# A change to a kernel

A Trainium2 kernel in Tile. Each change is traced through the code before it is run; then its result is given, and at the end why.

## The inputs

From the reference program:

~~~python
kernel_name = 'mk_gnn_resnorm_d1_gnn_r16_466f2a'
~~~

The reference program's inputs, by name, type and shape:

~~~text
x: float32 [3125, 128]
src: int32 [100000]
dst: int32 [100000]
edge_type_5: int32 [100000]
L0_gnn_W_Q: float32 [5, 8, 128, 16]
L0_gnn_W_K: float32 [5, 8, 128, 16]
L0_gnn_W_V: float32 [5, 8, 128, 16]
L0_gnn_attn_bias: float32 [5, 8]
L0_gnn_out_proj_w: float32 [128, 128]
L0_gnn_out_proj_b: float32 [128]
L0_gnn_ln_gamma: float32 [128]
L0_gnn_ln_beta: float32 [128]
~~~

## The kernel

This version passes the check below. Parts that the changes do not touch are left out, as marked.

~~~python
from contextlib import ExitStack
import concourse.bass as bass
import concourse.tile as tile
from concourse import mybir
from concourse._compat import with_exitstack
from concourse.masks import make_identity
F32 = mybir.dt.float32
BF16 = mybir.dt.bfloat16
I32 = mybir.dt.int32
AF = mybir.ActivationFunctionType
ALU = mybir.AluOpType
AX = mybir.AxisListType
PSUM = bass.MemoryType.PSUM
DRAM = bass.MemoryType.DRAM
P = 128
N = 3125
NT = 25
NP = NT * P
R = 5
HEADS = 8
HD = 16
H = 128
E = 100000
C = 782
EP = P * C
NROW = R * NP
QW = H + HEADS
KVW = 2 * H
SW = H + 2 * HEADS
J = 34
NG = C // J
LN_EPS = 1e-5
BIG = 1e30
NEG4 = -4e9
GE = 512
T = GE // P
NGR = -(-E // GE)
HG = 99
HR = NGR - HG
G3 = 3
STEPS = [G3] * ((NGR - 4) // G3) + [2, 2]
NST = len(STEPS)
G0 = [sum(STEPS[:k]) for k in range(NST + 1)]
AT = [(k, i) for k in range(NST) for i in range(STEPS[k])]
WN = 25
WR = WN * R
RH = 3
QN = 8
QR = QN * R
NTILE = -(-E // P)
LANES = R * HEADS
L3 = G3 * LANES
SEG = 64
WIDE = GE + 2 * SEG
MW = WIDE + 1
PADS = GE - SEG - (E - (NGR - 1) * GE) + (2 * HG - NGR) * (GE - SEG)
PW = H + HEADS
FAR = 4000
AHEAD = 3
KVB = 6
KVA = 3
SHUT = -(2.0 ** 126)
# ... lines 63 to 79 left out
):
    nc = tc.nc
    flag = ctx.enter_context(tc.tile_pool(name="flag", bufs=1))
    n_bad_i = flag.tile([1, 1], I32, name="n_bad_i")
# ... lines 84 to 89 left out
    with tc.If(n_bad > 0):
        general_path(
            tc, x, src, dst, edge_type, w_q, w_k, w_v, attn_bias, out_w, out_b, gamma, beta, out
        )
assert G0[-1] == NGR
def slack(b):
    n = min(P * b, N)
    e = E * n / N
    return int(5.0 * max(e * (1 - e / E), 0.0) ** 0.5) + 16 if 0 < n < N else 0
def full_at(b):
    last = P * E // N * (b + 1) + slack(b + 1)
    return -(-min(E, last) // GE) - 1 if b < NT - 1 else NGR - 1
def block_of(g):
    return min(
        b for b in range(NT)
        if b == NT - 1 or P * E // N * (b + 1) - slack(b + 1) >= min(E, (g + 1) * GE)
    )
def windowed_path(
    tc, n_bad_i, x, src, dst, edge_type, w_q, w_k, w_v, attn_bias, out_w, out_b, gamma, beta, out
):
    nc = tc.nc
    ctx = ExitStack()
    const = ctx.enter_context(tc.tile_pool(name="const", bufs=1))
    dram = ctx.enter_context(tc.tile_pool(name="dram", bufs=1, space=DRAM))
    kv_d = dram.tile([((NT - 1) * P + 64) * R, KVW], F32, name="kv_d")
    q_d = dram.tile([NP * R * 3, H], BF16, name="q_d")
    key_d = dram.tile([NGR, GE], BF16, name="key_d")
    msk_d = dram.tile([NGR, MW], BF16, name="msk_d")
    def keep(name, shape, dt=F32):
        return const.tile(shape, dt, name=name)
    idx = keep("idx", [P, T, NGR], I32)
    nkey = keep("nkey", [P, T, NGR])
    over = keep("over", [P, NGR, R])
# ... lines 123 to 132 left out
    def kv_tile(i):
        pool = ctx.enter_context(tc.tile_pool(name=f"kvp{i}", bufs=1))
        return pool.tile([P, T * G3, KVW], F32, name=f"kv{i}")
    early = [kv_tile(i) for i in range(KVA)]
    pre = ExitStack()
    load = pre.enter_context(tc.tile_pool(name="load", bufs=1))
    pps = pre.enter_context(tc.tile_pool(name="pps", bufs=1, space=PSUM))
    work = pre.enter_context(tc.tile_pool(name="work", bufs=2))
# ... lines 141 to 143 left out
    xn = keep("xn", [P, NT, H])
    nc.vector.memset(xn[:, NT - 1, :], 0.0)
    fr = load.tile([1, NGR * T], I32, name="fr")
    nc.vector.memset(fr[:, NTILE:], 0)
    wn = load.tile([2 * R * HEADS, H * HD], F32, name="wn")
    wnq = load.tile([R * HEADS, H * HD], F32, name="wnq")
    def load_x(c0, c1):
        nc.sync.dma_start(
            xn[:, c0:c1, :], x[c0 * P : c1 * P].rearrange("(i p) h -> p i h", p=P)
        )
# ... lines 154 to 168 left out
    def load_rows(name, a, pad):
        t = load.tile([HG, 2, GE], I32, name=name)
        nc.vector.memset(t[:, 1, :], pad)
        nc.sync.dma_start(t[:, 0, :], a[: HG * GE].rearrange("(g i) -> g i", i=GE))
        nc.sync.dma_start(
            t[: HR - 1, 1, :], a[HG * GE : (NGR - 1) * GE].rearrange("(g i) -> g i", i=GE)
        )
        rest = E - (NGR - 1) * GE
        nc.gpsimd.dma_start(
            t[HR - 1 : HR, 1, :rest], a[(NGR - 1) * GE :].rearrange("(g i) -> g i", g=1)
        )
        return t
    mid = SEG + 1
    dst_w = load.tile([HG, 2, mid + GE + SEG], I32, name="dst_w")
    nc.vector.memset(dst_w[:, 1, :], FAR)
    nc.vector.memset(dst_w[:, 0, :mid], -1)
    def rows_of(first, n):
        return bass.AP(
            tensor=dst.tensor, offset=dst.offset + first * GE - mid, ap=[[GE, n], [1, mid + GE + SEG]]
        )
# ... lines 189 to 193 left out
    rest = E - (NGR - 1) * GE
# ... lines 195 to 205 left out
    lr = load.tile([1, NGR], I32, name="lr")
# ... lines 207 to 212 left out
    base = load.tile([HG, 2], I32, name="base")
    def iota(name, pattern, n, base=0, mult=0, dt=F32, pool=const):
        t = pool.tile([P, n], dt, name=name)
        nc.gpsimd.iota(
            t, pattern=pattern, base=base, channel_multiplier=mult,
            allow_small_or_imprecise_dtypes=True,
        )
        return t
# ... lines 221 to 234 left out
    lo = load.tile([1, NGR], F32, name="lo")
    hi = load.tile([1, NGR], F32, name="hi")
# ... lines 237 to 244 left out
    def turn(b):
        tp = pps.tile([P, P], F32, name="tp", tag="tr", bufs=2)
        nc.tensor.transpose(tp, xn[:, b, :], ident)
        xT = work.tile([P, P], F32, name="xT", bufs=6)
        (nc.scalar.copy if b in (1, 3) else nc.vector.tensor_copy)(xT, tp)
        return xT
    xT = {b: turn(b) for b in range(4)}
    wkv = load.tile([P, R, 2, H], F32, name="wkv")
    kv_to = wkv.rearrange("h r s (k d) -> h s r k d", d=HD)
    q_to = wq.rearrange("h r (k d) -> h r k d", d=HD)
    for n, d0 in enumerate(range(0, HD, 4)):
        wp = pps.tile([P, 4, 2, R, HEADS], F32, name="wp", tag="pr", bufs=4)
# ... lines 257 to 265 left out
    def query_weights(d0):
        wp = pps.tile([P, 8, R, HEADS], F32, name="wpq", tag="wp", bufs=2)
        for d in range(8):
            nc.tensor.transpose(
                wp[:, d].rearrange("h r k -> h (r k)"), wnq[:, d0 + d :: HD],
                ident[: R * HEADS, : R * HEADS],
            )
        nc.scalar.copy(q_to[:, :, :, d0 : d0 + 8], wp.rearrange("h d r k -> h r k d"))
    frf = load.tile([1, NGR], F32, name="frf")
    gap = load.tile([P, NGR], F32, name="gap")
    def begins():
        nc.vector.tensor_copy(frf, fr[:, ::T])
        nc.vector.tensor_copy(first, fr[:, ::T])
        nc.vector.tensor_scalar_mul(first15, fr, float(R * 3))
        fp = pps.tile([P, NGR], F32, name="fp", tag="tr", bufs=2)
        nc.tensor.matmul(fp, ones[0:1, :], frf, start=True, stop=True)
        firsts = load.tile([P, NGR], F32, name="firsts")
        nc.vector.tensor_copy(firsts, fp)
        nc.vector.memset(gap[:, 0:1], 0.0)
        nc.vector.tensor_tensor(
            gap[:, 1:], firsts[:, 1:], firsts[:, : NGR - 1], op=ALU.subtract
        )
    def spills():
        nc.vector.scalar_tensor_tensor(
            gap[:, 1:], gap[:, 1:], float(R), nkey[:, T - 1, : NGR - 1],
            op0=ALU.mult, op1=ALU.add,
        )
        nc.vector.tensor_tensor(
            over,
            gap[:, :, None].to_broadcast([P, NGR, R]),
            nrel[:, None, :].to_broadcast([P, NGR, R]),
            op=ALU.is_equal,
        )
    row_in = keep("row_in", [P, 1])
    gather_heads = keep("gather_heads", [P, G3, HEADS])
    def lanes():
        third = load.tile([P, 2], I32, name="third")
# ... lines 303 to 315 left out
    def table(b, xT):
        n_ = P if b < NT - 1 else 64
        kvs = work.tile([P, R * 2, H], F32, name="kvs", bufs=3)
        wf = wkv.rearrange("h r s c -> h (r s) c")
        for n, (c0, c1) in enumerate(((0, 4), (4, 8), (8, 10))):
            pr = pps.tile([P, 4, H], F32, name="pr", tag="pr", bufs=4)
# ... lines 322 to 332 left out
    kvrow = load.tile([HG, 2, GE], F32, name="kvrow")
    keyr = load.tile([HG, 2, GE], F32, name="keyr")
    near = load.tile([HG, 2, T], F32, name="near")
    typr = load.tile([HG, 2, GE], F32, name="typr")
    def keys_a():
        nc.vector.tensor_copy(base, dst_r[:, :, 0])
        basef = load.tile([HG, 2], F32, name="basef")
        nc.vector.tensor_copy(basef, base)
        for s in range(2):
            nc.vector.tensor_scalar(
                keyr[:, s, :], dst_r[:, s, :], basef[:, s : s + 1], float(R),
                op0=ALU.subtract, op1=ALU.mult,
            )
        nc.vector.tensor_copy(near, keyr[:, :, ::P])
    def to_rows(rows, t):
        nc.scalar.dma_start(rows[:HG, :], t[:, 0])
        for p0, p1 in ((0, HR - 1), (HR - 1, HR)):
            nc.scalar.dma_start(rows[HG + p0 : HG + p1, :], t[p0:p1, 1])
    def keys_b():
        nc.vector.tensor_tensor(keyr, keyr, typ_r, op=ALU.add)
        keyb = load.tile([HG, 2, GE], BF16, name="keyb")
        nc.vector.tensor_tensor(
            keyb.rearrange("g s (t i) -> g (s t) i", i=P),
            keyr.rearrange("g s (t i) -> g (s t) i", i=P),
            near.rearrange("g s t -> g (s t)")[:, :, None].to_broadcast([HG, 2 * T, P]),
            op=ALU.subtract,
        )
        to_rows(key_d, keyb)
    def keys_c():
        nc.vector.scalar_tensor_tensor(
            kvrow.rearrange("g s i -> g (s i)"), src_r.rearrange("g s i -> g (s i)"), float(R),
            typ_r.rearrange("g s i -> g (s i)"), op0=ALU.mult, op1=ALU.add,
        )
        nc.scalar.copy(typr, typ_r)
    msk = load.tile([HG, 2, MW], BF16, name="msk")
    def masks_a():
        nc.vector.memset(msk[:, :, WIDE:], -BIG)
        nc.vector.tensor_tensor(
            msk[:, :, :WIDE], dst_w[:, :, :WIDE], dst_w[:, :, 1 : WIDE + 1], op=ALU.not_equal
        )
    def masks_b():
        nc.vector.tensor_scalar_mul(msk[:, :, :WIDE], msk[:, :, :WIDE], -BIG)
        to_rows(msk_d, msk)
    def along(a, s, put):
        ep = pps.tile([P, T, HG], F32, name="ep", tag="wp", bufs=2)
        for t in range(T):
            nc.tensor.transpose(ep[:, t, :], a[:, s, t * P : (t + 1) * P], ident[:HG, :HG])
        n = HR if s else HG
        put(ep[:, :, :n], slice(s * HG, s * HG + n), n)
    def put_idx(ep, g, n):
        nc.vector.tensor_copy(idx[:, :, g], ep)
    def put_key(ep, g, n):
        nc.scalar.mul(nkey[:, :, g], ep, -1.0)
    def turn_types(s):
        ep = pps.tile([P, T, HG], F32, name="ep", tag="wp", bufs=2)
        for t in range(T):
            nc.tensor.transpose(ep[:, t, :], typr[:, s, t * P : (t + 1) * P], ident[:HG, :HG])
        return ep
    def put_typ(ep, s, r):
        done, g0, n = 0, s * HG, HR if s else HG
        while done < n:
            k0 = AT[g0 + done][0]
            i = STEPS[k0]
            m = min(sum(c == i for c in STEPS[k0:]), (n - done) // i)
            nc.vector.tensor_scalar(
                shut[:, k0 : k0 + m, r, : T * i].rearrange("p k (t i) -> p k t i", i=i),
                ep[:, :, done : done + m * i].rearrange("p t (k i) -> p k t i", i=i),
                float(r), SHUT, op0=ALU.not_equal, op1=ALU.mult,
            )
            done += m * i
    def sorted_rows():
        srt = load.tile([HG, 2, GE], BF16, name="srt")
        nc.vector.tensor_tensor(
            srt[:, :, : GE - 1], dst_r[:, :, : GE - 1], dst_r[:, :, 1:], op=ALU.is_gt
        )
        nc.vector.tensor_reduce(vio[:HG, 0:1], srt[:, :, : GE - 1], AX.XY, ALU.add)
    def short_rows():
        lng = load.tile([HG, 2, GE - SEG], BF16, name="lng")
        nc.vector.tensor_tensor(
            lng, dst_r[:, :, : GE - SEG], dst_r[:, :, SEG:], op=ALU.is_equal
        )
        nc.vector.tensor_reduce(vio[:HG, 1:2], lng, AX.XY, ALU.add)
    def sorted_ends():
        lrf = load.tile([1, 2, NGR], F32, name="lrf")
# ... lines 417 to 430 left out
    def short_tiles():
        spans = load.tile([HG, 2, T], F32, name="spans")
# ... lines 433 to 439 left out
        last = load.tile([1, 1], F32, name="last")
# ... lines 441 to 446 left out
    def checks():
        vp = pps.tile([P, 8], F32, name="vp", tag="tr", bufs=2)
        nc.tensor.matmul(vp, ones, vio, start=True, stop=True)
        nc.vector.tensor_reduce(vio[:, 0:1], vp, AX.X, ALU.add)
        nc.vector.tensor_scalar_add(n_bad_i, vio[0:1, 0:1], -float(PADS + 1))
    typ_ep = {}
    def types(s, rs):
        def run():
            if s not in typ_ep:
                typ_ep[s] = turn_types(s)
            for r in rs:
                put_typ(typ_ep[s], s, r)
        return run
# ... lines 460 to 489 left out
    def store_rows(b, q3):
        nc.sync.dma_start(
            q_d[b * P * R * 3 : (b + 1) * P * R * 3, :].rearrange("(p c) h -> p (c h)", c=3 * R),
            q3.rearrange("p r s h -> p (r s h)"),
        )
    first_q = 4
    tps, xts, prs = [], [], []
    for b in range(first_q):
        tp = pps.tile([P, P], F32, name="tp", tag="tr", bufs=2)
        nc.tensor.transpose(tp, xn[:, b, :], ident)
        xt = work.tile([P, P], F32, name="xT", bufs=6)
        nc.scalar.copy(xt, tp)
        q3 = work.tile([P, R, 3, H], BF16, name="q3", bufs=3)
        for c0, c1 in ((0, RH), (RH, R)):
            n_ = c1 - c0
            pr = pps.tile([P, 4, H], F32, name="pr", tag="pr", bufs=4)
            nc.tensor.matmul(pr[:, :n_], xt, wq[:, c0:c1, :], start=True, stop=True)
            nc.scalar.copy(q3[:, c0:c1, 0, :], pr[:, :n_])
            rem = work.tile([P, RH, H], F32, name="rem", bufs=2)
# ... lines 509 to 523 left out
    ow = load.tile([P, H], F32, name="ow")
# ... lines 525 to 532 left out
    op_ = pps.tile([P, P], F32, name="op_", tag="tr", bufs=2)
# ... lines 534 to 536 left out
    ps = ctx.enter_context(tc.tile_pool(name="ps", bufs=1, space=PSUM))
    kvs_ = early + [kv_tile(i) for i in range(KVA, KVB)]
    flow = ctx.enter_context(tc.tile_pool(name="flow", bufs=2))
    live = {}
    def groups(k):
        return range(G0[k], G0[k + 1]) if 0 <= k < NST else ()
    def starts(table, a, b, engine):
        _, at = nc.values_load_multi_w_load_instructions(
            table[0:1, a:b],
            engines=[engine],
            min_val=0,
            max_val=(N - 1) * (R * 3 if table is first15 else 1),
            skip_runtime_bounds_check_because="destinations are nodes",
        )
        return at
    SPE, ACTE = mybir.EngineType.SP, mybir.EngineType.Activation
    def gather(k):
        kv, n = kvs_[k % KVB], len(groups(k))
        for i, g in enumerate(groups(k)):
            for t in range(-(-min(GE, E - g * GE) // P)):
                nc.gpsimd.indirect_dma_start(
                    out=kv[:, t * n + i, :], out_offset=None, in_=kv_d[:, :],
                    in_offset=bass.IndirectOffsetOnAxis(ap=idx[:, t, g : g + 1], axis=0),
                )
    def turn_q(b):
        tp = ps.tile([P, P], F32, name="tp", tag="fin")
        nc.tensor.transpose(tp, xn[:, b, :], ident)
        live["tp", b] = tp
    def turned(b):
        live["xT", b] = xT = flow.tile([P, P], F32, name="xTq", bufs=1)
        nc.scalar.copy(xT, live.pop(("tp", b)))
    def queries(b, c0, c1):
        if c0 == 0:
            live["q3", b] = flow.tile([P, R, 3, H], BF16, name="q3", bufs=1)
        pr = ps.tile([P, c1 - c0, H], F32, name="prq", tag="fin")
        nc.tensor.matmul(pr, live["xT", b], wq[:, c0:c1, :], start=True, stop=True)
        live["pr", b, c0] = pr, live["q3", b][:, c0:c1], c1 - c0
    def first_part(b, c0):
        pr, q3, n = live["pr", b, c0]
        nc.scalar.copy(q3[:, :, 0, :], pr)
    def remainder(b, c0):
        pr, q3, n = live.pop(("pr", b, c0))
        nc.vector.tensor_tensor(pr, pr, q3[:, :, 0, :], op=ALU.subtract)
        live["rem", b, c0] = pr, q3
    def second_part(b, c0):
        rem, q3 = live["rem", b, c0]
        nc.scalar.copy(q3[:, :, 1, :], rem)
    def third_part(b, c0):
        rem, q3 = live.pop(("rem", b, c0))
        nc.vector.tensor_tensor(q3[:, :, 2, :], rem, q3[:, :, 1, :], op=ALU.subtract)
    def store_q(b):
        live.pop(("xT", b))
        store_rows(b, live.pop(("q3", b)))
    def fetch(k):
        gs = groups(k)
        n = len(gs)
        kt = flow.tile([3 * QR, G3, GE], BF16, name="kt", bufs=2)
# ... lines 594 to 597 left out
        qw = flow.tile([3 * QR, T * G3, H], BF16, name="qw", bufs=3)
# ... lines 599 to 602 left out
    def fetch_masks(k):
        n = len(groups(k))
        live["mk", k] = mk = flow.tile([L3, MW], BF16, name="mk", bufs=3)
        rows = msk_d[G0[k] : G0[k] + n]
        nc.sync.dma_start(
            mk[: n * LANES, :],
            bass.AP(tensor=rows.tensor, offset=rows.offset, ap=[[MW, n], [0, LANES], [1, MW]]),
        )
    def spot(k):
        n = len(groups(k))
        hot = flow.tile([3 * QR, G3, GE], BF16, name="hot", bufs=2)
        nc.vector.tensor_scalar(
            hot[:, :n], live.pop(("kt", k))[:, :n], row_in[: 3 * QR], None, op0=ALU.is_equal
        )
        live["hot", k] = hot
    def spread_q(k):
        hot, qw, n = live.pop(("hot", k)), live.pop(("qw", k)), len(groups(k))
        live["qe", k] = qe = ps.tile([P, T * G3, H], F32, name="qe")
        for i in range(n):
            for t in range(T):
                nc.tensor.matmul(
                    qe[:, t * n + i, :], hot[:, i, t * P : (t + 1) * P], qw[:, t * n + i, :],
                    start=True, stop=True,
                )
    def heads(a):
        return a.rearrange("p g (k d) -> p g k d", d=HD)
    def products(k):
        n = T * len(groups(k))
        kv, qe = kvs_[k % KVB], live.pop(("qe", k))
        live["prod", k] = prod = flow.tile([P, T * G3, H], F32, name="prod", bufs=1)
        nc.vector.tensor_tensor(prod[:, :n], kv[:, :n, :H], qe[:, :n], op=ALU.mult)
    def lanes_of(k):
        if ("lx", k) not in live:
            live["lx", k] = flow.tile([P, T * (G3 + 1), R, HEADS], F32, name="lx", bufs=3)
        return live["lx", k]
    def near(a, k, p, i):
        q = slice(p, p + SEG)
        nc.vector.tensor_tensor(
            a,
            live["lg", k][q, i : i + 1, :].to_broadcast([SEG, R, HEADS]),
            shut[q, k, :, i : i + 1].to_broadcast([SEG, R, HEADS]),
            op=ALU.add,
        )
    def logits(k):
        n = len(groups(k))
        lg = ps.tile([P, T * G3 * HEADS], F32, name="lg", tag="small")
        lg = live["lg", k] = lg[:, : T * n * HEADS].rearrange("p (t k) -> p t k", k=HEADS)
        nc.vector.tensor_reduce(lg, heads(live.pop(("prod", k))[:, : T * n]), AX.X, ALU.add)
        if k:
            near(lanes_of(k - 1)[:SEG, len(groups(k - 1)) + 1], k, 0, 0)
        else:
            nc.vector.memset(lanes_of(0)[P - SEG :, (T - 1) * (G3 + 1)], 0.0)
        lx = lanes_of(k)
        nc.vector.tensor_tensor(
            lx.rearrange("p (t j) r k -> p t j r k", t=T)[:, :, 1 : n + 1],
            lg[:, :, None, :].to_broadcast([P, T * n, R, HEADS]).rearrange(
                "p (t i) r k -> p t i r k", t=T
            ),
            shut[:, k, :, : T * n].rearrange("p r n -> p n r")[:, :, :, None].to_broadcast(
                [P, T * n, R, HEADS]
            ).rearrange("p (t i) r k -> p t i r k", t=T),
            op=ALU.add,
        )
        del live["lg", k]
    def pass_on(k):
        n = len(groups(k))
        if k + 1 < NST:
            nc.scalar.copy(
                lanes_of(k + 1)[P - SEG :, (T - 1) * (G3 + 1)],
                live["lx", k][P - SEG :, (T - 1) * (G3 + 1) + n],
            )
        else:
            nc.vector.memset(live["lx", k][:SEG, n + 1], 0.0)
    def turned_lanes(k, c, p, w, j):
        n = len(groups(k))
        nc.tensor.transpose(
            live["lt", k][: n * LANES, c : c + w],
            live["lx", k][p : p + w, j : j + n].rearrange("p g r k -> p (g r k)"),
            ident[p : p + w, p : p + w],
        )
    def turn_logits(k):
        live["lt", k] = ps.tile([L3, 4 * GE // 2], F32, name="lt")
        for t in range(T):
            turned_lanes(k, 2 * SEG + t * P, 0, P, t * (G3 + 1) + 1)
        turned_lanes(k, SEG, P - SEG, SEG, (T - 1) * (G3 + 1))
    def turn_next(k):
        turned_lanes(k, 2 * SEG + GE, 0, SEG, 2)
        del live["lx", k]
    def keep_logits(k):
        n = len(groups(k)) * LANES
        ls = flow.tile([L3, GE], F32, name="ls", bufs=3)
        nc.scalar.copy(ls[:n], live["lt", k][:n, 2 * SEG : 2 * SEG + GE])
        live["ls", k] = ls
    def scans(k):
        n = len(groups(k)) * LANES
        mk, lt = live.pop(("mk", k)), live["lt", k][:n, SEG : SEG + WIDE]
        nc.vector.tensor_tensor_scan(
            lt, mk[:n, :WIDE], lt, -BIG, op0=ALU.add, op1=ALU.max
        )
        nc.vector.tensor_tensor_scan(
            lt[:, ::-1], mk[:n, WIDE:0:-1], lt[:, ::-1], -BIG, op0=ALU.add, op1=ALU.max
        )
    def less_max(k):
        n = len(groups(k)) * LANES
        lt, ls = live.pop(("lt", k)), live["ls", k]
        nc.vector.scalar_tensor_tensor(
            ls[:n], lt[:n, 2 * SEG : 2 * SEG + GE], floor[:n], ls[:n],
            op0=ALU.max, op1=ALU.subtract,
        )
    def exps(k):
        n = len(groups(k)) * LANES
        ls = live["ls", k]
        nc.scalar.activation(ls[:n], ls[:n], AF.Exp, scale=-0.25)
    def turn_exps(k):
        n = len(groups(k))
        ls = live.pop(("ls", k))
        ex = ps.tile([P, T * G3, HEADS], F32, name="ex", tag="small")[:, : T * n]
        for t in range(T):
            nc.tensor.matmul(
                ex[:, t * n : (t + 1) * n], ls[: n * LANES, t * P : (t + 1) * P],
                gather_heads[: n * LANES, :n], start=True, stop=True,
            )
        live["ex", k] = ex
    def weights(k):
        n = T * len(groups(k))
        wv = flow.tile([P, T * G3, PW], F32, name="wv")
        nc.scalar.copy(wv[:, :n, H:], live["ex", k])
        live["wv", k] = wv
    def weigh(k):
        n = T * len(groups(k))
        wv, kv, ex = live["wv", k], kvs_[k % KVB], live.pop(("ex", k))
        nc.vector.tensor_tensor(
            heads(wv[:, :n, :H]), heads(kv[:, :n, H:]),
            ex[:, :, :, None].to_broadcast([P, n, HEADS, HD]), op=ALU.mult,
        )
    def places(g):
        at = flow.tile([P, T, WR], F32, name="at", bufs=5)
        for t in range(T):
            nc.scalar.activation(
                at[:, t, :], row_at[:, :WR], AF.Abs, bias=nkey[:, t, g : g + 1], scale=1.0
            )
        nc.scalar.activation(at, at, AF.Relu, bias=1.0, scale=-1.0)
        live["at", g] = at
    def sums(g):
        k, i = AT[g]
        n = len(groups(k))
        if i == 0:
            live["both", k] = ps.tile([P, G3 * (PW + HEADS)], F32, name="both")
        pp = total(k)[:, i]
        at, wv = live.pop(("at", g)), live["wv", k]
        for t in range(T):
            if g and t == T - 1:
                last, j = AT[g - 1]
                nc.tensor.matmul(
                    pp[:R], over[:, g, :], live["wv", last][:, t * len(groups(last)) + j, :],
                    start=False, stop=False,
                )
            nc.tensor.matmul(
                pp[:WR], at[:, t, :], wv[:, t * n + i, :], start=(t == 0), stop=(t == T - 1)
            )
        if i == 0:
            live.pop(("wv", k - 1), None)
    def total(k):
        return live["both", k][:, : G3 * PW].rearrange("p (g c) -> p g c", g=G3)
    def norm(k):
        n, pp = len(groups(k)), total(k)
        tot = live["both", k][:, G3 * PW :].rearrange("p (g c) -> p g c", g=G3)[:WR, :n]
        nc.vector.tensor_scalar_add(tot, pp[:WR, :n, H:PW], 1e-12)
        den = flow.tile([WR, G3, HEADS], F32, name="den", bufs=1)[:, :n]
        nc.vector.reciprocal(den, tot)
        o5 = flow.tile([WR, G3, H], F32, name="o5")
        nc.vector.tensor_tensor(
            o5[:, :n].rearrange("p g (k d) -> p g k d", d=HD),
            pp[:WR, :n, :H].rearrange("p g (k d) -> p g k d", d=HD),
            den[:, :, :, None].to_broadcast([WR, n, HEADS, HD]),
            op=ALU.mult,
        )
        live["o5", k] = o5
        live.pop(("both", k))
    def relations(k):
        o5 = live.pop(("o5", k))
        live["nodes", k] = nodes = ps.tile([P, G3, WN], F32, name="nodes", tag="fin")
        for i, g in enumerate(groups(k)):
            nc.tensor.matmul(nodes[:, i], o5[:, i], rsum[:WR], start=True, stop=True)
    def by_node(k):
        for i, f in enumerate(starts(first, G0[k], G0[k + 1], ACTE)):
            nc.scalar.copy(oT[:, bass.ds(f, WN)], live["nodes", k][:, i])
    def project(b):
        n = min(P, N - b * P)
        pj = ps.tile([P, H], F32, name="pj", tag="fin")
        nc.tensor.matmul(pj[:n], oT[:, b * P : b * P + n], out_wT, start=True, stop=False)
        nc.tensor.matmul(pj[:n], ones[0:1, :n], lift, start=False, stop=True)
        live["pj", b] = pj
    def pair():
        return flow.tile([P, 2, nc.vector.BN_AGGR_DIM], F32, name="mv", bufs=4)
    def moments(mv, h, n):
        stats = flow.tile([P, nc.vector.BN_STATS_DIM], F32, name="stats")
        nc.vector.bn_stats(stats[:n], h)
        nc.vector.bn_aggr(mv[:n], stats[:n])
    def residual(b):
        n = min(P, N - b * P)
        if ("mv", b) not in live:
            live["mv", b] = pair()
            nc.vector.memset(live["mv", b], 0.0)
        xb = xn[:, b, :]
        nc.vector.tensor_tensor(xb[:n], xb[:n], beta_t[:n], op=ALU.add)
        h = flow.tile([P, H], F32, name="h", bufs=3)
        nc.vector.tensor_tensor(h[:n], live.pop(("pj", b))[:n], xb[:n], op=ALU.add)
        moments(live["mv", b][:, 0, :], h[:n], n)
        live["h", b] = h
    def roots(b):
        sd = flow.tile([P, 2], F32, name="sd")
        nc.scalar.activation(sd, live["mv", b][:, :, 1], AF.Sqrt, bias=eps_t, scale=1.0)
        live["sd", b] = sd
    def norms(b):
        sd, mv = live.pop(("sd", b)), live.pop(("mv", b))
        nc.vector.reciprocal(sd, sd)
        if b < NT:
            n = min(P, N - b * P)
            h = live.pop(("h", b))
            nc.vector.scalar_tensor_tensor(
                h[:n], h[:n], mv[:n, 0, 0:1], gamma_t[:n], op0=ALU.subtract, op1=ALU.mult
            )
            y = flow.tile([P, H], F32, name="y")
            nc.vector.scalar_tensor_tensor(
                y[:n], h[:n], sd[:n, 0:1], xn[:n, b, :], op0=ALU.mult, op1=ALU.add
            )
            if ("mv", b + 1) not in live:
                live["mv", b + 1] = pair()
                nc.vector.memset(live["mv", b + 1], 0.0)
            nxt = live["mv", b + 1]
            moments(nxt[:, 1, :], y[:n], n)
            live["y", b] = y
        if b:
            n = min(P, N - (b - 1) * P)
            z = flow.tile([P, H], F32, name="z")
            nc.vector.tensor_scalar(
                z[:n], live.pop(("y", b - 1))[:n], mv[:n, 1, 0:1], sd[:n, 1:2],
                op0=ALU.subtract, op1=ALU.mult,
            )
            live["z", b - 1] = z
    def store_z(b):
        n = min(P, N - b * P)
        nc.sync.dma_start(out[b * P : b * P + n, :], live.pop(("z", b))[:n, :])
    done_at = {b: min(AT[full_at(b)][0] + 3, NST + 1) for b in range(NT)}
    for b in range(1, NT):
        done_at[b] = max(done_at[b], done_at[b - 1] + 1)
    done_at[NT] = done_at[NT - 1] + 1
    block_at = {k: b for b, k in done_at.items()}
# ... lines 852 to 867 left out
    spot(1)
    def take(k):
        if k + 3 < NST:
            fetch(k + 3)
        if k + 1 < NST:
            fetch_masks(k + 1)
        if block_at.get(k - 2):
            store_z(block_at[k - 2] - 1)
    def finish(k):
        if groups(k):
            norm(k)
            relations(k)
            by_node(k)
    def shares(k):
        scans(k)
        less_max(k)
        exps(k)
    def exped(k):
        turn_exps(k)
        weights(k)
    def lanes_turned(k):
        turn_logits(k)
        keep_logits(k)
    for k in range(NST - 1):
        new, old = k >= 1, bool(groups(k - 2))
        q0 = q_at.get(k)
        q, c0, c1 = (
            (q_at[k - 1], 0, RH) if k - 1 in q_at
            else (q_at[k - 2], RH, R) if k - 2 in q_at else (None, 0, 0)
        )
        done, rooted = block_at.get(k), block_at.get(k - 1)
        sum_g, place_g = list(groups(k - 2)), list(groups(k - 2))[1:]
        def place_next():
            if place_g:
                places(place_g.pop(0))
        def sum_next():
            if sum_g:
                sums(sum_g.pop(0))
# ... lines 906 to 942 left out
        sum_next()
        if done is not None:
            project(done)
        if new:
            shares(k - 1)
        take(k)
        if c0:
            store_q(q)
        if groups(k - 1):
            places(G0[k - 1])
        sum_next()
        if rooted is not None:
            norms(rooted)
        if done is not None:
            residual(done)
            roots(done)
    k = NST - 1
    done, rooted = block_at.get(k), block_at.get(k - 1)
    exped(k - 2)
    lanes_turned(k - 1)
    places(G0[k - 2] + 1)
    products(k)
    finish(k - 3)
    weigh(k - 2)
    logits(k)
    pass_on(k)
    for g in groups(k - 2)[2:]:
        places(g)
    turn_next(k - 1)
    sums(G0[k - 2])
    shares(k - 1)
    take(k)
    lanes_turned(k)
    turn_next(k)
    for g in groups(k - 2)[1:]:
        sums(g)
    shares(k)
    if rooted is not None:
        norms(rooted)
    if done is not None:
        project(done)
        residual(done)
        roots(done)
    k = NST
    done, rooted = block_at.get(k), block_at.get(k - 1)
    take(k)
    for j in (k - 2, k - 1):
        exped(j)
        weigh(j)
        for g in groups(j):
            places(g)
        finish(j - 1)
        for g in groups(j):
            sums(g)
    if done is not None:
        project(done)
        residual(done)
    if rooted is not None:
        norms(rooted)
    finish(k - 1)
    if done is not None:
        roots(done)
    ahead = [b for b in range(NT) if done_at[b] > NST]
    for b in ahead:
        project(b)
        residual(b)
    for k in range(NST + 1, done_at[NT] + 3):
        done, rooted = block_at.get(k), block_at.get(k - 1)
        if rooted is not None:
            norms(rooted)
        if done is not None:
            roots(done)
        if block_at.get(k - 2):
            store_z(block_at[k - 2] - 1)
# ... lines 1017 to 1034 left out
):
    nc = tc.nc
    const = ctx.enter_context(tc.tile_pool(name="const", bufs=1))
    dram = ctx.enter_context(tc.tile_pool(name="dram", bufs=1, space=DRAM))
    ps = ctx.enter_context(tc.tile_pool(name="ps", bufs=1, space=PSUM))
    q_tab = dram.tile([NROW + 1, QW], F32, name="q_tab")
    kv_tab = dram.tile([NROW + 1, KVW], F32, name="kv_tab")
    presorted = dram.tile([EP, 2], I32, name="presorted")
    by_pair = dram.tile([EP, 2], I32, name="by_pair")
    states = dram.tile([EP + 1, SW], F32, name="states")
    edges = ctx.enter_context(tc.tile_pool(name="edges", bufs=1))
    pay = edges.tile([P, C, 2], I32, name="pay")
    pos = edges.tile([P, C], F32, name="pos")
    pos_i = edges.tile([P, C], I32, name="pos_i")
    ones_c = edges.tile([P, C], F32, name="ones_c")
    nc.vector.memset(ones_c, 1.0)
    load_ctx = ExitStack()
    load = load_ctx.enter_context(tc.tile_pool(name="load", bufs=1))
    def load_edges(name, a, pad):
        t = load.tile([P, C], I32, name=name)
        nc.vector.memset(t, pad)
        for p0, p1 in ((0, 112), (112, 127)):
            rows = a[p0 * C : p1 * C]
            nc.sync.dma_start(t[p0:p1, :], rows.rearrange("(p c) -> p c", c=C))
        rest = E - 127 * C
        nc.sync.dma_start(t[127:128, :rest], a[127 * C : E].rearrange("(p c) -> p c", p=1))
        return t
# ... lines 1062 to 1064 left out
    x_t = const.tile([P, NT, H], F32, name="x_t")
# ... lines 1066 to 1069 left out
    ident = const.tile([P, P], F32, name="ident")
    make_identity(nc, ident)
    step_i = const.tile([P, P], I32, name="step_i")
    nc.gpsimd.iota(step_i, pattern=[[1, P]], base=0, channel_multiplier=-1)
    lane = const.tile([P, P], BF16, name="lane")
# ... lines 1075 to 1077 left out
    row0 = const.tile([P, 1], F32, name="row0")
# ... lines 1079 to 1085 left out
    before = const.tile([P, P], F32, name="before")
    nc.vector.tensor_scalar(before, step_i, 0.0, None, op0=ALU.is_gt)
    upto = const.tile([P, P], F32, name="upto")
    nc.vector.tensor_scalar(upto, step_i, 0.0, None, op0=ALU.is_ge)
    ones = const.tile([P, P], F32, name="ones")
    nc.vector.memset(ones, 1.0)
    zeros = const.tile([1, KVW], F32, name="zeros")
# ... lines 1093 to 1102 left out
    def scatter(table, group):
        for j in range(C):
            st = nc.gpsimd.indirect_dma_start(
                out=table[:, :],
                out_offset=bass.IndirectOffsetOnAxis(ap=pos_i[:, j : j + 1], axis=0),
                in_=pay[:, j, :],
                in_offset=None,
            )
            tc.declare_no_dep(st.ins, group=group, reason="every edge has a row of its own")
            tc.add_to_no_dep_group(group, st.ins)
    digit = load.tile([P, C], I32, name="digit")
    here = load.tile([P, C], F32, name="here")
    run = load.tile([P, C], F32, name="run")
    off = load.tile([P, 1], F32, name="off")
    so_far = load.tile([P, 1], F32, name="so_far")
    value = load.tile([P, 1], F32, name="value")
    def rank_by_digit(n_values):
# ... lines 1120 to 1122 left out
        with tc.For_i(0, n_values, 1):
            nc.vector.tensor_scalar(here, digit, value, None, op0=ALU.is_equal)
            nc.vector.tensor_tensor_scan(run, ones_c, here, 0.0, op0=ALU.mult, op1=ALU.add)
            both = ps.tile([P, 2], F32, name="small", tag="small", bufs=2)
# ... lines 1127 to 1142 left out
    gamma_t = const.tile([P, H], F32, name="gamma_t")
    nc.sync.dma_start(gamma_t, gamma.partition_broadcast(P))
    beta_t = const.tile([P, H], F32, name="beta_t")
    nc.sync.dma_start(beta_t, beta.partition_broadcast(P))
    out_b_t = const.tile([P, H], F32, name="out_b_t")
    nc.sync.dma_start(out_b_t, out_b.partition_broadcast(P))
    eps_t = const.tile([P, 1], F32, name="eps_t")
    nc.vector.memset(eps_t, LN_EPS)
    def transposed(in_, name):
        t = ps.tile([P, P], F32, name=name, tag="tr", bufs=2)
        nc.tensor.transpose(t, in_, ident)
        return t
    out_wT = const.tile([P, H], F32, name="out_wT")
    with tc.tile_pool(name="proj", bufs=2) as proj:
        w = proj.tile([P, 3 * R, H], F32, name="w", bufs=1)
# ... lines 1158 to 1163 left out
        bias4 = proj.tile([P, R, HEADS], F32, name="bias4", bufs=1)
        nc.scalar.dma_start(bias4, attn_bias.partition_broadcast(P))
        nc.vector.tensor_scalar_mul(bias4, bias4, 4.0)
        ow = proj.tile([P, H], F32, name="ow", bufs=1)
# ... lines 1168 to 1171 left out
        for i in range(NT):
            xT = proj.tile([P, P], F32, name="xT")
            nc.vector.tensor_copy(xT, transposed(x_t[:, i, :], "xT_ps"))
            qs = proj.tile([P, R, QW], F32, name="qs")
            kvs = proj.tile([P, R, 2, H], F32, name="kvs")
            kvf = kvs.rearrange("p r s h -> p (r s) h")
            for n, (b0, b1) in enumerate(((0, 4), (4, 7), (7, 11), (11, 15))):
                pr = ps.tile([P, 4, H], F32, name="pr", bufs=3)
# ... lines 1180 to 1192 left out
    last_i = const.tile([P, P], I32, name="last_i")
    with tc.tile_pool(name="hist", bufs=2) as hist:
        digit_i = hist.tile([P, 2, C], I32, name="digit_i", bufs=1)
        nc.vector.tensor_scalar(digit_i[:, 0, :], pay[:, :, 1], P - 1, None, op0=ALU.bitwise_and)
        nc.vector.tensor_scalar(digit_i[:, 1, :], pay[:, :, 1], 7, None, op0=ALU.arith_shift_right)
        digits = hist.tile([P, 2, C], BF16, name="digits", bufs=1)
        nc.vector.tensor_copy(digits, digit_i)
        table = ps.tile([P, P], F32, name="table", tag="acc")
        for g in range(NG):
            hot = hist.tile([P, 2, J, P], BF16, name="hot")
# ... lines 1203 to 1217 left out
        n_edges = hist.tile([P, P], F32, name="n_edges", bufs=1)
        nc.vector.tensor_copy(n_edges, table)
        ends = ps.tile([P, 2, P], F32, name="ends", tag="acc")
        nc.tensor.matmul(ends[:, 0, :], upto, n_edges, start=True, stop=True)
        nc.tensor.matmul(ends[:, 1, :], ones, n_edges, start=True, stop=True)
        first = hist.tile([P, P + 1], F32, name="first", bufs=1)
# ... lines 1224 to 1228 left out
        last = hist.tile([P, P], F32, name="last", bufs=1)
        nc.vector.tensor_tensor(last, first[:, :P], ends[:, 0, :], op=ALU.add)
        nc.vector.scalar_tensor_tensor(last, n_edges, 0.0, last, op0=ALU.is_gt, op1=ALU.mult)
        nc.vector.tensor_scalar_add(last_i, last, float(EP))
    idx = edges.tile([P, C, 2], I32, name="idx")
    nc.sync.dma_start(idx, by_pair.rearrange("(p c) w -> p c w", c=C))
    reset = edges.tile([P, C], F32, name="reset")
# ... lines 1236 to 1238 left out
    trail = const.tile([P, SW], F32, name="trail")
    state_rows = states[:EP].rearrange("(p c) w -> p c w", c=C)
    with tc.tile_pool(name="flow", bufs=2) as flow:
        old = None
        for g in range(NG):
            j0 = g * J
            q = flow.tile([P, J, QW], F32, name="q")
            kv = flow.tile([P, J, KVW], F32, name="kv")
# ... lines 1247 to 1256 left out
            st = flow.tile([P, J, SW], F32, name="st")
# ... lines 1258 to 1261 left out
            lg = flow.tile([P, J, HEADS], F32, name="lg")
# ... lines 1263 to 1276 left out
            ex = flow.tile([P, 2, J, HEADS], F32, name="ex")
# ... lines 1278 to 1314 left out
    with tc.tile_pool(name="carry", bufs=1) as carry:
        key0 = carry.tile([P, 1], F32, name="key0")
        nc.vector.tensor_copy(key0, idx[:, 0, 1:2])
        key1 = carry.tile([P, 1], F32, name="key1")
        nc.vector.tensor_copy(key1, idx[:, C - 1, 1:2])
        same = carry.tile([P, P], F32, name="same")
# ... lines 1321 to 1328 left out
        shut = carry.tile([P, P], F32, name="shut")
# ... lines 1330 to 1333 left out
        wide = carry.tile([P, HEADS, P], F32, name="wide")
# ... lines 1335 to 1337 left out
        cm = carry.tile([P, HEADS], F32, name="cm")
        nc.vector.tensor_reduce(cm, wide, AX.X, ALU.max)
        part = carry.tile([P, HEADS, P], F32, name="part")
# ... lines 1341 to 1345 left out
        nc.scalar.activation(part, part, AF.Exp, scale=-0.25)
# ... lines 1347 to 1349 left out
        came = ps.tile([P, H + HEADS], F32, name="came", tag="acc")
# ... lines 1351 to 1355 left out
        lead = carry.tile([P, C], F32, name="lead")
        nc.vector.tensor_scalar(lead, idx[:, :, 1], key0, None, op0=ALU.is_equal)
        end = carry.tile([P, 1], F32, name="end")
        nc.vector.tensor_reduce(end, lead, AX.X, ALU.add)
        end_i = carry.tile([P, 1], I32, name="end_i")
        nc.vector.tensor_tensor(end_i, end, row0, op=ALU.add)
        got = carry.tile([P, SW], F32, name="got")
# ... lines 1363 to 1368 left out
        new = carry.tile([P, SW], F32, name="new")
        nm = new[:, H + HEADS :]
        nc.vector.tensor_tensor(nm, got[:, H + HEADS :], cm, op=ALU.max)
        f = carry.tile([P, 2, HEADS], F32, name="f")
        nc.vector.tensor_tensor(f[:, 0, :], got[:, H + HEADS :], nm, op=ALU.subtract)
        nc.vector.tensor_tensor(f[:, 1, :], cm, nm, op=ALU.subtract)
        nc.scalar.activation(f, f, AF.Exp, scale=0.25)
        add = carry.tile([P, H + HEADS], F32, name="add")
# ... lines 1377 to 1393 left out
    with tc.tile_pool(name="node", bufs=3) as node:
        def normed(y, h):
            stats = node.tile([P, nc.vector.BN_STATS_DIM], F32, name="stats")
            nc.vector.bn_stats(stats, h)
            mv = node.tile([P, nc.vector.BN_AGGR_DIM], F32, name="mv")
            nc.vector.bn_aggr(mv, stats)
            sd = node.tile([P, 1], F32, name="sd")
            nc.scalar.activation(sd, mv[:, 1:2], AF.Sqrt, bias=eps_t, scale=1.0)
            nc.vector.reciprocal(sd, sd)
            nc.vector.tensor_scalar(y, h, mv[:, 0:1], sd, op0=ALU.subtract, op1=ALU.mult)
        for i in range(NT):
            sg = node.tile([P, R, SW], F32, name="sg")
# ... lines 1406 to 1413 left out
            den = node.tile([P, R, HEADS], F32, name="den")
            nc.vector.tensor_scalar_add(den, sg[:, :, H : H + HEADS], 1e-12)
            nc.vector.reciprocal(den, den)
            o5 = node.tile([P, R, HEADS, HD], F32, name="o5")
# ... lines 1418 to 1424 left out
            o = node.tile([P, H], F32, name="o")
            nc.vector.tensor_reduce(o, o5.rearrange("p r k d -> p (k d) r"), AX.X, ALU.add)
            oT = node.tile([P, P], F32, name="oT")
            nc.scalar.copy(oT, transposed(o, "o_ps"))
            pj = ps.tile([P, H], F32, name="pj", tag="pr", bufs=3)
            nc.tensor.matmul(pj, oT, out_wT, start=True, stop=True)
            h = node.tile([P, H], F32, name="h")
            nc.vector.tensor_tensor(h, pj, out_b_t, op=ALU.add)
            nc.vector.tensor_tensor(h, h, x_t[:, i, :], op=ALU.add)
            y = node.tile([P, H], F32, name="y")
# ... lines 1435 to 1438 left out
            z = node.tile([P, H], F32, name="z")
# ... lines 1440 to 1442 left out
_INS = [
# ... lines 1444 to 1456 left out
def kernel(**inputs):
# ... lines 1458 to 1462 left out
    for name in _INS:
        a = np.ascontiguousarray(inputs[name])
        arrays[f"in_{name}"] = a
        args.append(
            nc.dram_tensor(f"in_{name}", a.shape, mybir.dt.from_np(a.dtype), kind="ExternalInput").ap()
        )
    args.append(nc.dram_tensor("out_0", (N, H), F32, kind="ExternalOutput").ap())
# ... lines 1470 to 1474 left out
~~~

## The check

Each version is built for the chip and then run in the instruction-level simulator with its race detector on. The run must end, and the outputs must be finite and agree with the reference within bounds. A version can fail by a data race, a semaphore race, a deadlock, NaN or inf, wrong values, a read of memory that it has not written, or a refusal by the build. The simulator fills memory that was never written with NaN and refuses most reads of bytes that still belong to an earlier tile. Tile gives a tile its slot at its first write; tiles of one tag take their slots in the order in which the code first writes them, while other ready work may be reordered; a deadlock over slots is found when the kernel is built. The race detector takes semaphore waits and drains, with what follows from them, as order. Queue order serves between TensorE's matmuls and transposes, except in the row-tile case below; on another engine it does not order a compute instruction's write after an earlier compute instruction's read, whatever the distance. It also counts as data races, when nothing orders them, two engines on one PSUM bank and 32-partition quadrant, reads included; two matmuls from different row tiles of one tiling mode into one bank and quadrant; and two Pool instructions in which different Q7 cores both read or both write the same 16 partitions, the cores being counted from each operand's start partition. A wait on an engine's compute instruction covers its earlier compute instructions. Most reads of SBUF or PSUM bytes last written under another tensor's name are refused, padding included.

## Change 1, to the kernel above

~~~diff
--- before.py
+++ after.py
@@ -99,6 +99,8 @@
 def full_at(b):
     last = P * E // N * (b + 1) + slack(b + 1)
     return -(-min(E, last) // GE) - 1 if b < NT - 1 else NGR - 1
+def tiles_of(g):
+    return -(-min(GE, E - g * GE) // P)
 def block_of(g):
     return min(
         b for b in range(NT)
@@ -553,7 +555,7 @@
     def gather(k):
         kv, n = kvs_[k % KVB], len(groups(k))
         for i, g in enumerate(groups(k)):
-            for t in range(-(-min(GE, E - g * GE) // P)):
+            for t in range(tiles_of(g)):
                 nc.gpsimd.indirect_dma_start(
                     out=kv[:, t * n + i, :], out_offset=None, in_=kv_d[:, :],
                     in_offset=bass.IndirectOffsetOnAxis(ap=idx[:, t, g : g + 1], axis=0),
@@ -643,9 +645,10 @@
             shut[q, k, :, i : i + 1].to_broadcast([SEG, R, HEADS]),
             op=ALU.add,
         )
-    def logits(k):
+    def logits(k, lg=None):
         n = len(groups(k))
-        lg = ps.tile([P, T * G3 * HEADS], F32, name="lg", tag="small")
+        if lg is None:
+            lg = ps.tile([P, T * G3 * HEADS], F32, name="lg", tag="small")
         lg = live["lg", k] = lg[:, : T * n * HEADS].rearrange("p (t k) -> p t k", k=HEADS)
         nc.vector.tensor_reduce(lg, heads(live.pop(("prod", k))[:, : T * n]), AX.X, ALU.add)
         if k:
@@ -680,8 +683,8 @@
             live["lx", k][p : p + w, j : j + n].rearrange("p g r k -> p (g r k)"),
             ident[p : p + w, p : p + w],
         )
-    def turn_logits(k):
-        live["lt", k] = ps.tile([L3, 4 * GE // 2], F32, name="lt")
+    def turn_logits(k, room=None):
+        live["lt", k] = ps.tile([L3, 4 * GE // 2], F32, name="lt") if room is None else room
         for t in range(T):
             turned_lanes(k, 2 * SEG + t * P, 0, P, t * (G3 + 1) + 1)
         turned_lanes(k, SEG, P - SEG, SEG, (T - 1) * (G3 + 1))
@@ -723,9 +726,10 @@
                 gather_heads[: n * LANES, :n], start=True, stop=True,
             )
         live["ex", k] = ex
-    def weights(k):
+    def weights(k, wv=None):
         n = T * len(groups(k))
-        wv = flow.tile([P, T * G3, PW], F32, name="wv")
+        if wv is None:
+            wv = flow.tile([P, T * G3, PW], F32, name="wv")
         nc.scalar.copy(wv[:, :n, H:], live["ex", k])
         live["wv", k] = wv
     def weigh(k):
@@ -737,28 +741,31 @@
         )
     def places(g):
         at = flow.tile([P, T, WR], F32, name="at", bufs=5)
-        for t in range(T):
+        n = tiles_of(g)
+        for t in range(n):
             nc.scalar.activation(
                 at[:, t, :], row_at[:, :WR], AF.Abs, bias=nkey[:, t, g : g + 1], scale=1.0
             )
-        nc.scalar.activation(at, at, AF.Relu, bias=1.0, scale=-1.0)
+        nc.scalar.activation(at[:, :n], at[:, :n], AF.Relu, bias=1.0, scale=-1.0)
         live["at", g] = at
     def sums(g):
         k, i = AT[g]
         n = len(groups(k))
-        if i == 0:
+        if i == 0 and ("both", k) not in live:
             live["both", k] = ps.tile([P, G3 * (PW + HEADS)], F32, name="both")
         pp = total(k)[:, i]
         at, wv = live.pop(("at", g)), live["wv", k]
-        for t in range(T):
-            if g and t == T - 1:
+        end = tiles_of(g) - 1
+        for t in range(end + 1):
+            if g and t == end:
                 last, j = AT[g - 1]
                 nc.tensor.matmul(
-                    pp[:R], over[:, g, :], live["wv", last][:, t * len(groups(last)) + j, :],
+                    pp[:R], over[:, g, :],
+                    live["wv", last][:, (T - 1) * len(groups(last)) + j, :],
                     start=False, stop=False,
                 )
             nc.tensor.matmul(
-                pp[:WR], at[:, t, :], wv[:, t * n + i, :], start=(t == 0), stop=(t == T - 1)
+                pp[:WR], at[:, t, :], wv[:, t * n + i, :], start=(t == 0), stop=(t == end)
             )
         if i == 0:
             live.pop(("wv", k - 1), None)
@@ -787,9 +794,9 @@
     def by_node(k):
         for i, f in enumerate(starts(first, G0[k], G0[k + 1], ACTE)):
             nc.scalar.copy(oT[:, bass.ds(f, WN)], live["nodes", k][:, i])
-    def project(b):
+    def project(b, tag="fin"):
         n = min(P, N - b * P)
-        pj = ps.tile([P, H], F32, name="pj", tag="fin")
+        pj = ps.tile([P, H], F32, name="pj", tag=tag)
         nc.tensor.matmul(pj[:n], oT[:, b * P : b * P + n], out_wT, start=True, stop=False)
         nc.tensor.matmul(pj[:n], ones[0:1, :n], lift, start=False, stop=True)
         live["pj", b] = pj
@@ -799,13 +806,16 @@
         stats = flow.tile([P, nc.vector.BN_STATS_DIM], F32, name="stats")
         nc.vector.bn_stats(stats[:n], h)
         nc.vector.bn_aggr(mv[:n], stats[:n])
-    def residual(b):
+    def shifted(b):
         n = min(P, N - b * P)
         if ("mv", b) not in live:
             live["mv", b] = pair()
             nc.vector.memset(live["mv", b], 0.0)
         xb = xn[:, b, :]
         nc.vector.tensor_tensor(xb[:n], xb[:n], beta_t[:n], op=ALU.add)
+    def residual(b):
+        n = min(P, N - b * P)
+        xb = xn[:, b, :]
         h = flow.tile([P, H], F32, name="h", bufs=3)
         nc.vector.tensor_tensor(h[:n], live.pop(("pj", b))[:n], xb[:n], op=ALU.add)
         moments(live["mv", b][:, 0, :], h[:n], n)
@@ -882,9 +892,9 @@
         scans(k)
         less_max(k)
         exps(k)
-    def exped(k):
+    def exped(k, wv=None):
         turn_exps(k)
-        weights(k)
+        weights(k, wv)
     def lanes_turned(k):
         turn_logits(k)
         keep_logits(k)
@@ -954,66 +964,79 @@
         if rooted is not None:
             norms(rooted)
         if done is not None:
+            shifted(done)
             residual(done)
             roots(done)
     k = NST - 1
-    done, rooted = block_at.get(k), block_at.get(k - 1)
-    exped(k - 2)
+    o = k - 2
+    rest = [b for b in range(NT) if done_at[b] >= k]
+    begun = rest[0] - 1
+    assert done_at[begun] == k - 1 and rest == [NT - 2, NT - 1]
+    assert full_at(rest[0]) < G0[k] and len(groups(k)) == 2
+    exped(o)
     lanes_turned(k - 1)
-    places(G0[k - 2] + 1)
+    places(G0[o] + 1)
     products(k)
-    finish(k - 3)
-    weigh(k - 2)
-    logits(k)
+    room = ps.tile([P, T * G3, H], F32, name="qe").rearrange("p n h -> p (n h)")
+    logits(k, room[:, 2 * GE :])
+    weigh(o)
+    turn_next(k - 1)
     pass_on(k)
-    for g in groups(k - 2)[2:]:
-        places(g)
-    turn_next(k - 1)
-    sums(G0[k - 2])
-    shares(k - 1)
-    take(k)
-    lanes_turned(k)
+    turn_logits(k, room[:L3, : 2 * GE])
     turn_next(k)
-    for g in groups(k - 2)[1:]:
-        sums(g)
-    shares(k)
-    if rooted is not None:
-        norms(rooted)
-    if done is not None:
-        project(done)
-        residual(done)
-        roots(done)
-    k = NST
-    done, rooted = block_at.get(k), block_at.get(k - 1)
-    take(k)
-    for j in (k - 2, k - 1):
-        exped(j)
-        weigh(j)
-        for g in groups(j):
-            places(g)
-        finish(j - 1)
-        for g in groups(j):
-            sums(g)
-    if done is not None:
-        project(done)
-        residual(done)
-    if rooted is not None:
-        norms(rooted)
-    finish(k - 1)
-    if done is not None:
-        roots(done)
-    ahead = [b for b in range(NT) if done_at[b] > NST]
-    for b in ahead:
-        project(b)
-        residual(b)
-    for k in range(NST + 1, done_at[NT] + 3):
-        done, rooted = block_at.get(k), block_at.get(k - 1)
-        if rooted is not None:
-            norms(rooted)
-        if done is not None:
-            roots(done)
-        if block_at.get(k - 2):
-            store_z(block_at[k - 2] - 1)
+    scans(k - 1)
+    norm(o - 1)
+    relations(o - 1)
+    by_node(o - 1)
+    sums(G0[o])
+    keep_logits(k)
+    places(G0[o] + 2)
+    less_max(k - 1)
+    exps(k - 1)
+    scans(k)
+    less_max(k)
+    exps(k)
+    sums(G0[o] + 1)
+    places(G0[k - 1])
+    exped(k - 1)
+    weigh(k - 1)
+    sums(G0[o] + 2)
+    places(G0[k - 1] + 1)
+    exped(k, kvs_[(k - 3) % KVB][:, :, :PW])
+    weigh(k)
+    live["both", k - 1] = room[:, 2 * GE : 2 * GE + G3 * (PW + HEADS)]
+    sums(G0[k - 1])
+    places(G0[k])
+    norm(o)
+    relations(o)
+    by_node(o)
+    sums(G0[k - 1] + 1)
+    places(G0[k] + 1)
+    norms(begun)
+    for b in rest:
+        shifted(b)
+    norm(k - 1)
+    sums(G0[k])
+    relations(k - 1)
+    by_node(k - 1)
+    sums(G0[k] + 1)
+    project(rest[0], "small")
+    store_z(begun - 1)
+    norm(k)
+    relations(k)
+    by_node(k)
+    residual(rest[0])
+    roots(rest[0])
+    project(rest[1])
+    norms(rest[0])
+    store_z(rest[0] - 1)
+    residual(rest[1])
+    roots(rest[1])
+    norms(rest[1])
+    store_z(rest[0])
+    roots(NT)
+    norms(NT)
+    store_z(rest[1])
     ctx.close()
 @with_exitstack
 def general_path(
~~~

### Trace

1. The hunks, in order.
   - `tiles_of(g)` is new, and `gather` calls it in place of the same expression.
   - `logits(k, lg=None)` and `turn_logits(k, room=None)` may take PSUM space from the caller.
   - `weights(k, wv=None)` and `exped(k, wv=None)` may take an SBUF view.
   - `places` and `sums` run over `tiles_of(g)` tiles, and `both` may be preset.
   - `project(b, tag)` can use tag "small".
   - `residual` is split into `shifted` and `residual`, both called in the loop.
   - The tail is rewritten. `room` is one more `qe` tile that carries lg(65), lt(65) and both(64). wv(65) sits in a kv tile. The `take` and `finish` calls are unrolled.

2. Constants. NGR = 196, since 195·512 = 99840 leaves 160 edges. STEPS is 64 threes and two twos, so NST = 66. Step 63 holds groups 189–191, step 64 holds 192–193, step 65 holds 194–195. In the tail k = 65 and o = 63. `G0[o] + 2` = 191 exists.

3. Do the asserts hold? P·E//N = 4096.
   - `full_at(22)`: 94208 + 385 = 94593, giving group 184, step 61, done_at 64.
   - `full_at(23)`: 98304 + 220 = 98524, giving group 192, step 64, done_at min(67, 67) = 67.
   - Block 24 gets 68 and block 25 gets 69.
   - Hence `rest` = [23, 24], `begun` = 22, done_at[22] = 64 = k−1, 192 < G0[65] = 194, and step 65 has two groups. All hold.

4. Short last group: tiles_of(195) = 2, every other group 4. For g = 195, `places` writes at[:, 0:2] and `sums` reads t = 0, 1 only, so no unwritten tile of `at` is read. At t = 0 start is true; at t = 1 = `end` the spill matmul runs with `(T - 1) * 2 + 0` = 6, the last tile of group 194, and then the closing matmul. For g = 194, end = 3 and the row is 3·2+1 = 7 of step 64. Are real edges lost? Edges 160 and up of group 195 do not exist, so tiles 2 and 3 are wholly padding. The counts agree.

5. PSUM budget. qe is 1536 fp32 (3 banks), lt 1024 (2), and small, both and fin 1 each: 8 banks. `room` reuses tag qe and adds none. Its slot frees after `products(k)`, the last reader of qe(65), which is written before `logits(k, ...)`, the first write to room. No later tile has that tag, so nothing waits for room.

6. Layout in room. lt(65) is `room[:L3, : 2 * GE]`, banks 0 and 1. lg(65) takes 64 columns from 1024, bank 2. `turn_logits` and `turn_next` write columns 64–128, 128–640 in four pieces, and 640–704; no piece crosses column 512. `scans` reads 64–704, all written on rows 0–79. The two half-height transposes, from row tiles 64 and 0, land at 64 (bank 0) and 640 (bank 1), so they do not share a bank.

7. Is lx(65) whole before those transposes? `logits(k)` fills its groups and also the spill entry of lx(64) through `near`; `pass_on(k)` takes its else branch and memsets lx(65)[:64, 3]; both come before `turn_logits(k, ...)` and `turn_next(k)`. `turn_next(k - 1)` comes after `near` and before `scans(k - 1)`. The entry that step 64 hands to lx(65) is in a loop part left out and is not altered.

8. Does both(64) in bank 2 meet lg(65)? lg's last read is the add inside `logits(k)`, well before `sums(G0[k - 1])`, and it is the same tensor, so Tile orders the write after it. The Trainium skill's PSUM page says a first_mm matmul clears the written bits of its whole bank on its quadrants, not the data. Groups 192 and 193 accumulate one after the other at columns 0 and 136 of that bank, each opened by start=True, and the first is complete before the second opens. tot is at columns 408–432, inside the 432 that the slice spans. DVE's scans of lt(65) use other banks, so PE writing bank 2 does not collide with them.

9. The real both tag: both(62) is read by `norm(o - 1)` before `sums(G0[o])` writes both(63); `norm(o)` comes before `sums(G0[k])` writes both(65). `("both", k) not in live` skips the allocation for step 64 only. No cycle over this slot.

10. wv(65) in `kvs_[(k - 3) % KVB]`: 62 % 6 = 2. Steps 60–65 own slots 0–5 and no gather follows 65. Step 62 is weighed before the tail, whose first weighing is `weigh(o)`, step 63; `weigh(65)` reads slot 5, a different tile. The view [P, 12, 136] has columns 128–136 written by `weights` and 0–128 by `weigh` for 8 rows, under the same tensor name that the matmuls read. Tile places the write after step 62's reads. wv(64) takes the slot of wv(62), whose last reader is the spill matmul in `sums(G0[o])`, written earlier.

11. Tag small: ex(63) is read by `weigh(o)`, then ex(64) by `weigh(k - 1)`, ex(65) by `weigh(k)`, then pj(23). Each tile's readers precede the next first write. pj needs 512 bytes, within the bank. Tag fin: nodes 62, 63, 64, 65, then pj(24), each consumed by its `by_node` before the next. at has five buffers, with at most three tiles waiting in the tail.

12. Can `project(23)` precede `by_node(65)`? Block 23's edges end by 98524 under the slack that done_at already assumes, and group 192 ends at 98816. `by_node(k - 1)` has copied groups 192 and 193. Groups 194 and 195 begin at 99328, beyond block 23. The dynamic write into oT after that read is an ordinary tracked hazard. `project(24)` follows `by_node(k)`.

13. Block bookkeeping. `norms(22)` makes z(21) and mv(23); `shifted` adds beta to xn for 23 and 24 once each, and creates mv(24). `norms(23)` makes z(22), `norms(24)` z(23) and mv(25), `norms(25)` z(24). Stores: 21, 22, 23, 24. z(20) was stored by take(63) in the loop, because done_at[21] = 61. Is anything lost with the removed `take(65)`? Step 68 does not exist, nor does mask 66, and block_at has no 63. Four mv buffers hold 22–25.

14. Operand legality: `near`, `weigh` and `norm` still have one PSUM tensor each, the other input in SBUF; Pool touches no PSUM. Redefining `rest` late reaches no printed closure, since `load_rows` has its own.

15. Forecast: no fault found. The riskiest new access is both(64) in the bank that held lg(65). It is closed by lg's last read inside `logits(k, room[:, 2 * GE :])`, on the same tensor, with start=True opening each group. A clean run is expected.

Verdict before the run: it passes the check (chance of passing: 85 in 100).

### Result

The version passed the check.

## Why change 1 passed

A near version deadlocked:

~~~text
DeadlockException: Deadlock detected!
Tile lg_13184 (needed by I-13185, InstTensorReduce from kernel.py::652) is waiting for a slot of tag 'small' of pool 'ps' (bufs=1); all of that tag's slots are held by ex_13161.
If the tiles on a line above must be live at the same time, raise bufs= for their tag or give some of them another tag.
  line 1491, in kernel: with tile.TileContext(nc) as tc:
~~~

From that version to this one:

~~~diff
--- before.py
+++ after.py
@@ -646,7 +646,8 @@
             op=ALU.add,
         )
-    def logits(k):
+    def logits(k, lg=None):
         n = len(groups(k))
-        lg = ps.tile([P, T * G3 * HEADS], F32, name="lg", tag="small")
+        if lg is None:
+            lg = ps.tile([P, T * G3 * HEADS], F32, name="lg", tag="small")
         lg = live["lg", k] = lg[:, : T * n * HEADS].rearrange("p (t k) -> p t k", k=HEADS)
         nc.vector.tensor_reduce(lg, heads(live.pop(("prod", k))[:, : T * n]), AX.X, ALU.add)
@@ -726,7 +727,8 @@
             )
         live["ex", k] = ex
-    def weights(k):
+    def weights(k, wv=None):
         n = T * len(groups(k))
-        wv = flow.tile([P, T * G3, PW], F32, name="wv")
+        if wv is None:
+            wv = flow.tile([P, T * G3, PW], F32, name="wv")
         nc.scalar.copy(wv[:, :n, H:], live["ex", k])
         live["wv", k] = wv
@@ -891,7 +893,7 @@
         less_max(k)
         exps(k)
-    def exped(k):
+    def exped(k, wv=None):
         turn_exps(k)
-        weights(k)
+        weights(k, wv)
     def lanes_turned(k):
         turn_logits(k)
@@ -976,9 +978,9 @@
     places(G0[o] + 1)
     products(k)
-    logits(k)
+    room = ps.tile([P, T * G3, H], F32, name="qe").rearrange("p n h -> p (n h)")
+    logits(k, room[:, 2 * GE :])
     weigh(o)
     turn_next(k - 1)
     pass_on(k)
-    room = ps.tile([P, T * G3, H], F32, name="qe").rearrange("p n h -> p (n h)")
     turn_logits(k, room[:L3, : 2 * GE])
     turn_next(k)
@@ -1001,5 +1003,5 @@
     sums(G0[o] + 2)
     places(G0[k - 1] + 1)
-    exped(k)
+    exped(k, kvs_[(k - 3) % KVB][:, :, :PW])
     weigh(k)
     live["both", k - 1] = room[:, 2 * GE : 2 * GE + G3 * (PW + HEADS)]
~~~

The place most likely to break was the PSUM slot that lg(65) takes. The rewritten tail calls `logits(k, ...)` ahead of `weigh(o)`, the last reader of ex(63). Tag "small" has one slot, and ex(63) holds it from `exped(o)` until `weigh(o)`.

The near version still called `logits(k)` there, so lg asked for tag "small". Its message says lg_13184, needed by an InstTensorReduce, waits for a slot held by ex_13161. ex_13161 is likely ex(63). The reduce and `weigh(o)` are both VectorE work, and the release stands behind the waiter. The deciding rule comes from the message: a tile cannot take a tag's only slot while the earlier tile holds it. The kernel before the change wrote `weigh(k - 2)` ahead of `logits(k)`, which freed the slot first.

Here `logits(k, room[:, 2 * GE :])` puts lg into a qe tile. That tag's earlier holder, qe(65), is last read in `products(k)`, which precedes it, so the wait can end. No later tile asks for tag qe. lg uses 64 columns from 1024, clear of lt(65) in columns 0–1024.

Whether the near version's wv(65), in its own two-slot tag, would also have stalled is not run.

On a chip. No chip run of this version is shown, and a pass in the simulator leaves that open.

The trace in hindsight. Steps 5 and 11 decided it: qe's last reader precedes room's first write, and each "small" tile's readers precede the next one. Step 11 lists that tag without lg(65), correctly, but no step says why lg had to leave it. Step 15 ranks both(64) in lg's bank as riskiest; the near run points to lg's slot instead.

Step 8 is false in "tot is at columns 408–432": step 64 has two groups, so `[:WR, :n]` covers 408–424. Nothing follows from it.

Step 10's "Step 62 is weighed before the tail" and step 7's entry handed on by step 64 rest on left-out loop lines. The pass settles both for the simulator, and with them the dynamic write into oT in step 12.

To carry over. When a tail is reordered under `tc.manual_schedule()` and a tag has one slot, check for each tile that the last reader of the tile holding the slot is written before the new tile's first write, especially when both run on one engine.
